# A change to a kernel

A Trainium2 kernel in Tile. Each change is traced through the code before it is run; then its result is given, and at the end why.

## The inputs

The reference program's inputs, by name, type and shape:

~~~text
x: float32 [8, 256, 256]
ctx_1024: float32 [8, 77, 256]
fside_BxS2_0: float32 [8, 77]
mask_BxS2_bk0: bool [8, 77]
g_xattn: float32 [4]
g_ffn: float32 [4]
L0_xattn_Wq: float32 [256, 256]
L0_xattn_bq: float32 [256]
L0_xattn_Wk: float32 [256, 256]
L0_xattn_bk: float32 [256]
L0_xattn_Wv: float32 [256, 256]
L0_xattn_bv: float32 [256]
L0_ffn_gate_w: float32 [8, 256]
L0_ffn_gate_bias: float32 [8]
L0_ffn_w1: float32 [8, 256, 256]
L0_ffn_w3: float32 [8, 256, 256]
L0_ffn_w2: float32 [8, 256, 256]
L0_ffn_sw1: float32 [512, 256]
L0_ffn_sw3: float32 [512, 256]
L0_ffn_sw2: float32 [256, 512]
L1_xattn_Wq: float32 [256, 256]
L1_xattn_Wk: float32 [256, 256]
L1_xattn_Wv: float32 [256, 256]
L1_xattn_Wo: float32 [256, 256]
L1_ffn_centroids: float32 [8, 256]
L1_ffn_ln_g: float32 [8, 256]
L1_ffn_ln_b: float32 [8, 256]
L1_ffn_w1: float32 [8, 256, 1024]
L1_ffn_b1: float32 [8, 1024]
L1_ffn_w2: float32 [8, 1024, 256]
L1_ffn_b2: float32 [8, 256]
L2_xattn_ln_x_g: float32 [256]
L2_xattn_ln_x_b: float32 [256]
L2_xattn_ln_l_g: float32 [256]
L2_xattn_ln_l_b: float32 [256]
L2_xattn_q_gamma: float32 [64]
L2_xattn_k_gamma: float32 [64]
L2_xattn_W_q: float32 [256, 256]
L2_xattn_W_kv: float32 [256, 512]
L2_xattn_W_out: float32 [256, 256]
L2_xattn_b_out: float32 [256]
L2_ffn_Ws1: float32 [256, 128]
L2_ffn_Ws2: float32 [128, 256]
L2_ffn_W1: float32 [8, 256, 128]
L2_ffn_W2: float32 [8, 128, 256]
L2_ffn_Wr: float32 [256, 8]
L3_xattn_Wq: float32 [256, 256]
L3_xattn_bq: float32 [256]
L3_xattn_Wkv: float32 [256, 512]
L3_xattn_bkv: float32 [512]
L3_xattn_Wp: float32 [256, 256]
L3_xattn_bp: float32 [256]
L3_ffn_Wg: float32 [256, 8]
L3_ffn_bg: float32 [8]
L3_ffn_We: float32 [8, 256, 256]
L3_ffn_be: float32 [8, 256]
~~~

## The kernel

This version passes the check below. Parts that the changes do not touch are left out, as marked.

~~~python
from contextlib import ExitStack
import concourse.bass as bass
import concourse.tile as tile
from concourse import mybir
from concourse.masks import make_identity
from concourse._compat import with_exitstack
F32 = mybir.dt.float32
F32R = mybir.dt.float32r
BF16 = mybir.dt.bfloat16
I32 = mybir.dt.int32
AF = mybir.ActivationFunctionType
ALU = mybir.AluOpType
AX = mybir.AxisListType
P = 128
B, S, S2, D = 8, 256, 77, 256
NT = B * S // P
E = 8
EPS = 1e-5
NEG = -3.0e38
# ... lines 20 to 29 stand in the diff
    ("L0_bq", 2), ("L0_bk", 2), ("L2_xg", 2), ("L2_xb", 2), ("L2_lg", 2), ("L2_lb", 2),
    ("L3_bq", 2), ("L3_bk", 2),
):
    COLS[_name] = _n
    _n += _w
NCOLS = _n
ROWS = {}
_n = 0
for _name, _w in (
    ("g", 8), ("L0_gbias", 8), ("L3_bg", 8), ("L0_bv", 256), ("L2_bout", 256), ("L2_qg", 64),
    ("L2_kg", 64), ("L3_bv", 256), ("L3_bp", 256), ("fill", NT), ("page", 2 * E * E),
    ("first", TILES2), ("wrap", NB - 1),
):
    ROWS[_name] = (_n, _n + _w)
# ... lines 44 to 52 stand in the diff
    extra = list(extra)
    works = iter(works)
    more = True
    turn = 0
    while more or live or extra:
        if more and turn % every == 0:
            new = next(works, None)
            if new is None:
                more = False
            else:
                new = new if isinstance(new, list) else [new]
                live[:0] = new[:1]
                live += new[1:]
        turn += 1
        for w in list(live):
            if next(w, "end") == "end":
                live.remove(w)
        for w in list(extra):
            if next(w, "end") == "end":
                extra.remove(w)
def once(ready, work):
# ... lines 74 to 76 left out
def f32(ap):
    return ap.bitcast(F32)
@with_exitstack
def tile_gated_blocks(ctx: ExitStack, tc: tile.TileContext, a, out):
    nc = tc.nc
    const = ctx.enter_context(tc.tile_pool(name="const", bufs=1))
    act = ctx.enter_context(tc.tile_pool(name="act", bufs=1))
    small = ctx.enter_context(tc.tile_pool(name="small", bufs=4))
    dram = ctx.enter_context(tc.tile_pool(name="dram", bufs=1, space=bass.MemoryType.DRAM))
    ps2 = ctx.enter_context(tc.tile_pool(name="ps2", bufs=3, space=bass.MemoryType.PSUM))
    ps1 = ctx.enter_context(tc.tile_pool(name="ps1", bufs=5, space=bass.MemoryType.PSUM))
    def score_bank(name):
        return ps2.tile([P, 512], F32, tag="score", name=name)
    def one_bank(name):
        return ps1.tile([P, 512], F32, tag="one", name=name)
    def T(tag, shape, name, dt=F32):
        return act.tile(shape, dt, tag=tag, bufs=BUFS[tag], name=name)
# ... lines 94 to 98 left out
    rows = const.tile([P, NROWS], F32, tag="rows", name="rows")
# ... lines 100 to 102 left out
    def after(ins, earlier, why):
        tc.add_manual_dep(
            ins, earlier.name,
            mybir.DependencyInfo(mybir.DependencyClass.Sync, mybir.DependencyReason.DATA),
            reason=why,
        )
    def weights(src, name):
# ... lines 110 to 112 left out
    ident = const.tile([P, P], F32, tag="ident", name="ident")
    make_identity(nc, ident)
    identr = const.tile([P, P], F32R, tag="identr", name="identr")
# ... lines 116 to 122 left out
    ones = const.tile([P, P], BF16, tag="ones", name="ones")
# ... lines 124 to 141 left out
    head8 = blocks(8, 16, "head8")
    head4 = const.tile([P, 4], F32, tag="head4", name="head4")
# ... lines 144 to 147 left out
    def row(name, n=P):
        lo, hi = ROWS[name]
# ... lines 150 to 154 left out
    def lower(dst, src, high):
        nc.vector.tensor_tensor(dst, src, f32(high), ALU.subtract)
    def mm3(o, pairs, last=True):
        n = len(pairs)
        for i, ((lh, ll), (rh, rl)) in enumerate(pairs):
            nc.tensor.matmul(o, lh, rh, start=(i == 0), stop=False)
            nc.tensor.matmul(o, lh, rl, start=False, stop=False)
            nc.tensor.matmul(o, ll, rh, start=False, stop=last and i == n - 1)
# ... lines 163 to 165 left out
    def normalize(src, dst, n, name, np_=P, twice=None, by_act=True, also=None):
        mv = small.tile([P, 8, 2], F32, tag="mv", name=f"mv{name}")
        for j in range(n):
            st = small.tile([P, 6], F32, tag="st", name=f"st{name}_{j}")
# ... lines 170 to 172 left out
        last = []
# ... lines 174 to 207 left out
        xn = T(tag, [P, 2, D], f"xn_{name}_{b}")
        last = normalize(lambda j: x[2 * b + j], lambda j: xn[:, j, :], 2, f"{name}_{b}")
        return xn, last[-1]
    def transposed(src, name):
        pt = one_bank(f"pt_{name}").rearrange("p (c q) -> p c q", c=2)
# ... lines 213 to 218 left out
    def two_parts(pt, name, tags=("xTh", "xTl")):
# ... lines 220 to 225 left out
        src = a[f"wattn{layer}"]
        n = src.shape[2]
        st = weights(src.rearrange("p c n -> p (c n)"), f"wst{layer}")
# ... lines 229 to 231 left out
        if layer in (1, 3):
# ... lines 233 to 243 left out
        st = T(tags[0], shape, f"cxs_{name}")
# ... lines 245 to 251 left out
        half = B * S2 // 2
# ... lines 253 to 264 left out
    def normed_out(t, av, heads, w, gate, name):
        hd = D // heads
        avv = av[:, : heads * (hd + 1)].rearrange("p (h d) -> p h d", d=hd + 1)
        rec = small.tile([P, 16, 1], F32, tag="rec", name=f"rec_{name}_{t}")
        nc.vector.reciprocal(rec[:, :heads, :], avv[:, :, hd : hd + 1])
        o = T("o", [P, D], f"o_{name}_{t}")
        nc.vector.tensor_tensor(
            o.rearrange("p (h d) -> p h d", d=hd),
            avv[:, :, :hd],
            rec[:, :heads, :].to_broadcast([P, heads, hd]),
            ALU.mult,
        )
        yield
        po = one_bank(f"po_{name}_{t}")[:, :D].rearrange("p (c q) -> p c q", c=2)
        for c in range(2):
            nc.tensor.transpose(po[:, c, :], o[:, c * P : (c + 1) * P], ident)
        oh = T("oTh", [P, 2, P], f"oTh_{name}_{t}", F32R)
        ol = T("oTl", [P, 2, P], f"oTl_{name}_{t}", F32R)
        nc.scalar.copy(oh, po)
        lower(ol, po, oh)
        yield
        py = one_bank(f"py_{name}_{t}")
        mm3(py[:, :D], list(zip(chunks((oh, ol), 0, P), chunks(w, 768, 1024))))
        add_scaled(t, py[:, :D], gate)
    def attention0(extra):
        w = attn_weights(0)
        gate = th[:, 0:1]
# ... lines 292 to 304 left out
        done = set()
        def work(b, got):
            qT = got["q"]
            ps = one_bank(f"s_L0_{b}")
            psv = ps[:, : 2 * S2].rearrange("p (j k) -> p j k", k=S2)
# ... lines 310 to 319 left out
            first = nc.vector.tensor_reduce(m[:, :2, :], psv, AX.X, ALU.max).ins
            if not cleared:
                clear(first)
            sp = T("sp", [P, 2, S2], f"sp_L0_{b}")
# ... lines 324 to 328 left out
            pT = T("pT", [S2, 2 * P], f"pT_L0_{b}")
            nc.scalar.activation(pT, pt[:S2, : 2 * P], AF.Exp)
            yield
            for j in range(2):
                t = 2 * b + j
                av = one_bank(f"av_L0_{t}")
# ... lines 335 to 343 left out
        def prepare(b, got):
            xn, _ = norm_seq(b, "A0")
            yield
            xT = two_parts(transposed(xn, f"A0_{b}"), f"A0_{b}")
            yield
            qT = got["q"] = T("a", [P, 2, 256], f"qT_L0_{b}")
            pq = one_bank(f"pq_L0_{b}").rearrange("p (c q) -> p c q", c=2)
            for c in range(2):
                mm3(pq[:, c, :], list(zip(chunks(w, c * P, (c + 1) * P), chunks(xT, 0, 256))))
                nc.vector.tensor_scalar(qT[:, c, :], pq[:, c, :], col("L0_bq", c), None, ALU.add)
        def works():
            got = [{} for _ in range(B)]
            for n in range(B + 2):
                yield ([work(n - 2, got[n - 2])] if n > 1 else []) + (
                    [prepare(n, got[n])] if n < B else []
                )
        skewed(works(), 2, extra(done))
    def key_biases():
        src = T("b", [2, B * S2], "fside")
        nc.sync.dma_start(out=src, in_=a["fside"].partition_broadcast(2))
        kb = T("b", [2, B * S2], "kb", F32R)
        part = T("b", [2, B * S2], "fside_hi")
        nc.vector.tensor_copy(kb, src)
# ... lines 367 to 379 stand in the diff
        n = B * 8 * 34
        vp = R[:, :n].rearrange("p (b g d) -> p b g d", b=B, d=34)
        vr = R[:, n : 2 * n].rearrange("p (b h d) -> p b h d", b=B, d=17)
        nc.gpsimd.memset(R[:, :n], 0.0)
        nc.gpsimd.memset(vp[:K0, :, :, 16:17], 1.0)
        nc.gpsimd.memset(vp[K0:, :, :, 33:34], 1.0)
        mask16 = last8[: 8 * K1].unsqueeze(1).to_broadcast([8 * K1, 2, 8])
        nc.gpsimd.memset(R[:, n : 2 * n], 0.0)
        def put_keys(c, cs, pk):
            h, l = (k[:, c, cs] for k in khl)
            if kbias is None:
                nc.scalar.copy(h, pk)
                lower(l, pk, h)
            else:
                nc.scalar.activation(h, pk, AF.Identity, bias=col(kbias, c))
                nc.vector.scalar_tensor_tensor(
                    l, pk, col(kbias, c), f32(h), ALU.add, ALU.subtract
# ... lines 397 to 402 stand in the diff
            mm3(pv[:, :D], list(zip(chunks(cx, 0, P), chunks(w, 512, 768))))
            mm3(pv[: 8 * K1, D:], list(zip(chunks(cx, P, CD), chunks(w, 512, 768))))
            pvp = pv[:, :D].rearrange("p (g i d) -> p g i d", i=2, d=16)
            pvr = pv[: 8 * K1, D:].rearrange("p (h d) -> p h d", d=16)
            if vbias is None:
                for i in range(2):
                    s = slice(K0 * i, K0 * (i + 1))
                    nc.scalar.copy(vp[s, b, :, 17 * i : 17 * i + 16], pvp[s, :, i, :])
            else:
                vb = row(vbias).rearrange("p (g i d) -> p g i d", i=2, d=16)
                for i in range(2):
                    s = slice(K0 * i, K0 * (i + 1))
                    nc.vector.tensor_tensor(
                        vp[s, b, :, 17 * i : 17 * i + 16], pvp[s, :, i, :], vb[s, :, i, :], ALU.add
                    )
                nc.vector.tensor_tensor(
                    pv[: 8 * K1, D:], pv[: 8 * K1, D:], row(vbias, 8 * K1), ALU.add
                )
            nc.vector.tensor_tensor(
                vr[: 8 * K1, b, :, :16].rearrange("p (c h) d -> p c h d", c=2),
                pvr.rearrange("p (c h) d -> p c h d", c=2),
                mask16.unsqueeze(3).to_broadcast([8 * K1, 2, 8, 16]), ALU.mult,
            )
            nc.gpsimd.tensor_copy(
                vr[: 8 * K1, b, :, 16:17].rearrange("p (c h) d -> p c h d", c=2),
# ... lines 428 to 507 stand in the diff
            xn, normed[b] = norm_seq(b, f"A{layer}")
# ... lines 509 to 522 stand in the diff
            q = got["q"] = (
                T("qh", [P, 2, 256], f"qh_{L}_{b}", F32R),
                T("ql", [P, 2, 256], f"ql_{L}_{b}", F32R),
            )
            pq = one_bank(f"pq_{L}_{b}").rearrange("p (c q) -> p c q", c=2)
            for c in range(2):
                mm3(pq[:, c, :], list(zip(chunks(w, c * P, (c + 1) * P), chunks(xT, 0, 256))))
            if qbias is None:
                nc.scalar.copy(q[0], pq)
                lower(q[1], pq, q[0])
            else:
                for c in range(2):
                    nc.scalar.activation(
                        q[0][:, c, :], pq[:, c, :], AF.Identity, bias=qbias[:, c : c + 1]
                    )
                    nc.vector.scalar_tensor_tensor(
# ... lines 539 to 555 stand in the diff
            nc.gpsimd.tensor_tensor(
                ss[:np_, i : i + 16], ss[:np_, i : i + 16], half_down[:np_, :], ALU.pow
            )
    def attention2():
        w = attn_weights(2)
        gate = th[:, 2:3]
        bout = row("L2_bout")
        nc.vector.tensor_scalar(bout, bout, gate, None, ALU.mult)
# ... lines 564 to 570 stand in the diff
        vc = R[:S2, B * D : B * D + B * 260].rearrange("p (b h d) -> p b h d", b=B, d=65)
        cx = T("w", [S2, B, D], "cx")
        nc.sync.dma_start(out=cx, in_=a["ctx"])
        normalize(lambda b: cx[:, b, :], lambda b: cx[:, b, :], B, "cx", S2, by_act=False)
# ... lines 575 to 577 left out
        half = B * S2 // 2
        for c in range(2):
            for n in range(2):
                pt = one_bank(f"pt_cx_{c}_{n}")
                for i in range(4):
                    nc.tensor.transpose(
                        pt[:, i * S2 : (i + 1) * S2],
                        cx[:, 4 * n + i, c * P : (c + 1) * P],
                        ident[:S2, :S2],
                    )
                nc.scalar.activation(
                    cxT[:, c, n * half : (n + 1) * half], pt[:, :half],
# ... lines 590 to 615 left out
        nk = S + S2
        done = set()
        away = []
        def prepare(b, got, fetch):
            fetch(b, normed.get(b - 2))
            yield
            xn = T("xn", [P, 2, D], f"xn_A2_{b}")
# ... lines 623 to 659 left out
            nc.vector.tensor_tensor(
                qk.rearrange("p j (h d) -> p (j h) d", d=64),
                qk.rearrange("p j (h d) -> p (j h) d", d=64),
                ss.rearrange("p j h -> p (j h)").unsqueeze(2).to_broadcast([P, 16, 64]), ALU.mult,
            )
            k = qk[:, :, D:].rearrange("p j (h d) -> p j h d", d=64)
            nc.gpsimd.tensor_tensor(
                k, k, gam.unsqueeze(1).to_broadcast([P, 2, 4, 64]), ALU.mult
            )
            qs = T("b", [P, 2, 4, P], f"qs_{b}", F32R)
            kh = T("a", [P, 2, 4, P], f"kh_{b}", F32R)
            kl = T("kdl", [P, 2, 256], f"kl_{b}", F32R)
            qv = qk[:, :, :D].rearrange("p j (g i d) -> p j g i d", i=2, d=64)
            qsv = qs.rearrange("p j (g i) d -> p j g i d", i=2)
            for i in range(2):
                hi = qsv[:, :, :, i, 64 * i : 64 * i + 64]
                nc.scalar.copy(hi, qv[:, :, :, i, :])
                nc.vector.tensor_tensor(
                    qsv[:, :, :, i, 64 - 64 * i : 128 - 64 * i], qv[:, :, :, i, :], f32(hi),
                    ALU.subtract,
                )
            for i in range(2):
                nc.scalar.copy(kh[:, :, :, 64 * i : 64 * i + 64], k)
# ... lines 683 to 689 stand in the diff
                nc.scalar.copy(ckh[:, :, 64 * i : 64 * i + 64], kb)
            nc.vector.tensor_tensor(
                ckl.rearrange("p (h d) -> p h d", d=64), kb, f32(ckh[:, :, :64]), ALU.subtract
            )
            yield
            qT = T("a", [P, 4, 256], f"qT_L2_{b}", F32R)
            for g in range(2):
                pt = one_bank(f"ptq_L2_{b}_{g}").bitcast(F32R)
                for i in range(2):
                    for j in range(2):
                        nc.tensor.transpose(
                            pt[:, i * 256 + j * P : i * 256 + (j + 1) * P],
                            qs[:, j, 2 * g + i, :], identr,
                        )
                nc.scalar.copy(
# ... lines 705 to 707 left out
            kth = T("kdh", [P, 4, nk + 1], f"kth_{b}", F32R)
            ktl = T("kdl", [P, 2, nk + 1], f"ktl_{b}", F32R)
            for h in range(6):
                pt = one_bank(f"ptk_L2_{b}_{h}").bitcast(F32R)
                i = h % 2
                for j in range(2):
                    src = kh[:, j, h, :] if h < 4 else kl[:, j, i * P : (i + 1) * P]
                    nc.tensor.transpose(pt[:, j * P : (j + 1) * P], src, identr)
                src = ckh[:, h, :] if h < 4 else ckl[:, i * P : (i + 1) * P]
                nc.tensor.transpose(pt[:, S : nk + 1], src, identr[: S2 + 1, : S2 + 1])
                nc.scalar.copy(kth[:, h, :] if h < 4 else ktl[:, i, :], f32(pt[:, : nk + 1]))
            got["a"] = qT, kth, ktl, vl
# ... lines 720 to 726 stand in the diff
                    h = 2 * c + i
                    ps = score_bank(f"s_L2_{t}_{h}")
                    r = slice(64 * i, 64 * i + 64)
                    q = qT[:, h, j * P : (j + 1) * P]
                    nc.tensor.matmul(ps[:, : nk + 1], q, kth[:, h, :], start=True, stop=False)
                    nc.tensor.matmul(
                        ps[:, : nk + 1], q[r], ktl[r, c, :], start=False, stop=True
                    )
                    nc.vector.tensor_tensor(
                        ps[:, S:nk], ps[:, S:nk], away[0][:, b, :], ALU.add
                    )
                    nc.vector.tensor_reduce(m[:, h, :], ps[:, :nk], AX.X, ALU.max)
                    nc.vector.tensor_scalar(
# ... lines 740 to 746 stand in the diff
                for h in range(4):
                    nc.tensor.transpose(
# ... lines 749 to 755 stand in the diff
            av = one_bank(f"av_L2_{t}")
            for h in range(4):
# ... lines 758 to 764 stand in the diff
                    )
                if h == 1:
                    yield
            yield from normed_out(t, av, 4, w, gate, "L2")
            done.add(t)
        normed = {}
        def works(fetch):
            got = [{} for _ in range(B)]
            for n in range(B + 2):
                new = [prepare(n, got[n], fetch)] if n < B else []
                yield ([work(2 * n - 4, got[n - 2])] if n > 1 else []) + new
                yield [work(2 * n - 3, got[n - 2])] if n > 1 else []
        def run(fetch, extra):
            kept = T("sp", [P, B, S2], "kept", mybir.dt.uint8)
            nc.sync.dma_start(
                out=kept.rearrange("p b k -> p (b k)"), in_=a["mask"].partition_broadcast(P)
            )
            away.append(T("w", [P, B, S2], "away"))
            nc.vector.tensor_scalar(away[0], kept, 1.0, -NEG, ALU.subtract, ALU.mult)
            skewed(works(fetch), 2, extra(done))
        return run
    def rt(name, n=E, nt=TB, bufs=None):
        tag = "route" if n == E else "gate" if name.startswith("gate") else "route1"
        bufs = {"route": 14, "gate": 2 * NB, "route1": 10}[tag]
        return small.tile([P, nt, n], F32, tag=tag, bufs=bufs, name=name)
# ... lines 790 to 816 left out
    def two_best(s, name):
        best1, hot1 = first_best(s, f"{name}_1")
        rest = rt(f"rest_{name}", nt=s.shape[1])
# ... lines 820 to 834 left out
    class Slots:
        def __init__(self, ntiles, name):
            self.n, self.name = ntiles, name
            self.hb = small.tile([P, NT, E], BF16, tag="hb", bufs=1, name=f"hb_{name}")
            self.has = small.tile([P, NB + 1, E], F32, tag="has", bufs=1, name=f"has_{name}")
# ... lines 840 to 844 left out
            self.new = small.tile([P, NB, E], F32, tag="new", bufs=1, name=f"new_{name}")
# ... lines 846 to 938 left out
    class Places:
# ... lines 940 to 975 left out
        def gather(self, b, pos, behind):
            n = min(self.n, (b // 2 + 1) * TB * len(pos[0]) + E - 1)
            for k in range(len(pos[0])):
                for t in (2 * b, 2 * b + 1):
                    ins = nc.gpsimd.indirect_dma_start(
# ... lines 981 to 990 left out
                    if behind is not None:
                        tc.add_manual_dep(
# ... lines 993 to 996 left out
                            reason="earlier sequences come first",
                        )
        def run(self, pos, eid, srcs, work, late=False):
            def works():
                for i in range(self.n):
                    if i % 4 == 0:
                        n = min(4, self.n - i)
                        xt = self.tiles(i, n)
                        yt = T("sp", [P, 4, D], f"yt_{self.name}_{i}")
                    e = nc.sync.value_load(eid[0:1, i : i + 1], min_val=0, max_val=E - 1)
                    w = [
                        weights(src[bass.ds(e, 1), :, :].rearrange("o p f -> p (o f)"),
                                f"w{k}_{self.name}_{i}")
                        for k, src in enumerate(srcs)
                    ]
                    one = self.one(work, i, xt[:, i % 4, :], w, e, yt, i % 4, n, i - i % 4)
                    yield [iter(()), one] if late else one
            skewed(works())
            return lambda b, behind=None: self.gather(b, pos, behind)
        def one(self, work, i, xt, w, e, yt, j, n, i0):
# ... lines 1017 to 1033 left out
    def halves_of_two(name):
        both = [
# ... lines 1036 to 1040 left out
        return lambda b: both[b // 4][:, b % 4]
    def when_done(done, k):
        return lambda: all(t in done for t in range(k * TB, (k + 1) * TB))
    def gates_of(hots, scores, scale, name):
        gates = []
        for c, hot in enumerate(hots):
# ... lines 1047 to 1049 left out
            nc.vector.tensor_reduce(g, prod, AX.X, ALU.add)
            nc.vector.tensor_scalar(g, g, scale, None, ALU.mult)
            gates.append(g)
        return gates
    def routes(route, done, first=()):
        def each():
            yield from first
            for k in range(NB):
                yield from once(when_done(done, k), route(k))
        return [each()]
    def shareds(shared, got):
        for b in range(B):
# ... lines 1062 to 1078 stand in the diff
        got = [{} for _ in range(B)]
        normed = []
        def route(k):
            if not normed:
                normed.append(halves_of_two("F0"))
            xns = []
            logits = rt(f"logits0_{k}", nt=TB)
            for b in (2 * k, 2 * k + 1):
                xn = normed[0](b)
                normalize(lambda j: x[2 * b + j], lambda j: xn[:, j, :D], 2, f"F0_{b}")
                xns.append(xn)
                yield
                pt = transposed(xn, f"F0_{b}")
                xT = plain_features(pt, f"F0_{b}")
                got[b]["x"] = two_parts(pt, f"F0_{b}", ("fTh", "fTl"))
# ... lines 1094 to 1141 left out
        def extra(done):
            return routes(route, done, shared_weights()) + [shareds(shared, got)]
        def run(before):
            eid = slots.experts()
            attend = before()
            fetch = places.run(pos, eid, [a["w0"]], work)
            return lambda extra: attend(fetch, extra)
        def work(name, pt, w, e, y, gate):
            xT = plain_tokens(pt, name)
            yield
            w = w[0]
            w13 = w[:, :1024].rearrange("p (i c f) -> p i c f", i=2, c=2)
            w2 = w[:, 1024:1536].rearrange("p (f d) -> p f d", d=D)
            pu = one_bank(f"pu_{name}")
            puv = pu.rearrange("p (i f q) -> p i f q", i=2, f=2)
            for i in range(2):
                for f in range(2):
                    for dc in range(2):
                        nc.tensor.matmul(
                            puv[:, i, f, :], w13[:, i, dc, f * P : (f + 1) * P], xT[:, dc, :],
                            start=(dc == 0), stop=(dc == 1),
                        )
            h = T("oTl", [P, 2, P], f"h_{name}")
            nc.scalar.activation(h, puv[:, 0], AF.Silu)
            nc.vector.tensor_tensor(h, h, puv[:, 1], ALU.mult)
            yield
            py = one_bank(f"py_{name}")
            for f in range(2):
                nc.tensor.matmul(
                    py[:, :D], h[:, f, :], w2[:, f, :], start=(f == 0), stop=(f == 1)
                )
            nc.vector.tensor_scalar(y, py[:, :D], gate, None, ALU.mult)
# ... lines 1174 to 1190 left out
        places = Places(TILES1, "F1")
# ... lines 1192 to 1223 left out
        def extra(done):
            return routes(route, done)
# ... lines 1226 to 1267 left out
    def experts2():
# ... lines 1269 to 1279 left out
        places = Places(TILES1, "F2")
        slots = Slots(TILES1, "F2")
        pos = []
        got = [{} for _ in range(B)]
# ... lines 1284 to 1348 left out
        def extra(done):
            return routes(route, done, shared_weights()) + [shareds(shared, got)]
        def run(before):
            eid = slots.experts()
            attend = before()
            fetch = places.run(pos, eid, [a["w2"]], work)
            return lambda extra: attend(fetch, extra)
        def work(name, pt, w, e, y, gate):
            xT = plain_tokens(pt, name)
            yield
            w = w[0]
            pu = one_bank(f"pu_{name}")
            for dc in range(2):
                nc.tensor.matmul(
                    pu[:, :P], w[:, dc * P : (dc + 1) * P], xT[:, dc, :],
                    start=(dc == 0), stop=(dc == 1),
                )
            h = T("oTl", [P, P], f"h_{name}")
            square_relu(h, pu[:, :P])
            yield
            py = one_bank(f"py_{name}")
            nc.tensor.matmul(py[:, :D], h, w[:, 256:512], start=True, stop=True)
            nc.vector.tensor_scalar(y, py[:, :D], gate, None, ALU.mult)
        return extra, run
    def experts3():
        tg = th[:, 7:8]
        w3 = []
        def split_weights(c):
            wh = T("w", [P, 2048], f"w3h_{c}", F32R)
            wl = T("w", [P, 2048], f"w3l_{c}", F32R)
            for lo in (0, 1024):
                st = T("a", [P, 1024], f"w3_{c}_{lo}")
# ... lines 1381 to 1385 left out
        def work(b):
            name = f"F3_{b}"
            xn, _ = norm_seq(b, "F3", "a")
# ... lines 1389 to 1424 left out
        def extra(done):
            def pipeline():
                for c in range(2):
                    yield from split_weights(c)
                live = []
                b, turn = 0, 4
                while b < B or live:
                    if b < B and turn >= 4 and {2 * b, 2 * b + 1} <= done:
                        live.append(work(b))
                        b += 1
                        turn = 0
                    turn += 1
                    for w in list(live):
                        if next(w, "end") == "end":
                            live.remove(w)
                    yield
            return [pipeline()]
        return extra
    for t in range(2, NT):
        nc.scalar.dma_start(out=x[t], in_=x_in[t])
    gatew = const.tile([P, 4, 2, E], F32, tag="gatew", name="gatew")
    nc.scalar.dma_start(out=gatew, in_=a["gatew"])
    ebias = const.tile([E, D], F32, tag="ebias", name="ebias")
    nc.scalar.dma_start(out=ebias, in_=a["ebias"])
    scratch = [
        dram.tile([TILES2 * P, n], F32, tag=f"scratch{i}", name=f"scratch{i}")
# ... lines 1451 to 1456 stand in the diff
        cleared.append(
            nc.sync.dma_start(
                out=scratch[0].rearrange("(n p) d -> p n d", p=P),
                in_=zeros.unsqueeze(1).to_broadcast([P, TILES2, D + 1]),
# ... lines 1461 to 1466 stand in the diff
        bq = const.tile([P, 2], F32, tag="bq", name="bq3")
        bq_in = cols[:, COLS["L3_bq"] : COLS["L3_bq"] + 2]
        nc.vector.tensor_scalar(bq, bq_in, 0.25, None, ALU.mult)
        return attention16(3, th[:, 3:4], "L3_bk", "L3_bv", bq, None, bp)
    extra, run = experts0()
    attention0(extra)
    attend = run(lambda: attention16(1, th[:, 1:2], None, None, None, key_biases(), None))
    extra, run = experts1()
    attend(extra)
    attend = run(attention2)
    extra, run = experts2()
    attend(extra)
    attend = run(layer3)
    attend(experts3())
def _layout(i):
    import numpy as np
    def split(w):
        return w.reshape(-1, P, w.shape[-1]).transpose(1, 0, 2)
    def flat(*ws):
        return np.concatenate([split(w).reshape(P, -1) for w in ws], axis=1)
    def features(v):
        return v.reshape(-1, P).T
    a = {}
    a["x"] = i["x"]
    ctx = i["ctx_1024"]
# ... lines 1492 to 1499 stand in the diff
    bkv = i["L3_xattn_bkv"].reshape(16, 2, 16)
    for layer, ws in enumerate(
        (
            (i["L0_xattn_Wq"].T, i["L0_xattn_Wk"].T, i["L0_xattn_Wv"].T),
            tuple(i[f"L1_xattn_W{n}"].T for n in "qkvo"),
            (i["L2_xattn_W_q"], i["L2_xattn_W_kv"], i["L2_xattn_W_out"]),
            (
                i["L3_xattn_Wq"], kv[:, :, 0].reshape(D, D), kv[:, :, 1].reshape(D, D),
# ... lines 1508 to 1510 left out
    ):
        a[f"wattn{layer}"] = split(np.concatenate(ws, axis=1))
    a["gatew"] = np.stack(
# ... lines 1514 to 1519 left out
        axis=1,
# ... lines 1521 to 1529 left out
    a["w1"] = np.stack(
        [
            np.concatenate(
# ... lines 1533 to 1536 left out
                axis=1,
# ... lines 1538 to 1557 left out
    rows = {
# ... lines 1559 to 1568 left out
        "page": P * np.concatenate(
            [np.triu(np.ones((E, E), np.float32), 1), np.tril(np.ones((E, E), np.float32), -1)],
            axis=1,
# ... lines 1572 to 1596 left out
~~~

## The check

Each version is built for the chip and then run in the instruction-level simulator with its race detector on. The run must end, and the outputs must be finite and agree with the reference within bounds. A version can fail by a data race, a semaphore race, a deadlock, NaN or inf, wrong values, a read of memory that it has not written, or a refusal by the build. The simulator fills memory that was never written with NaN and refuses most reads of bytes that still belong to an earlier tile. Tile gives a tile its slot at its first write; tiles of one tag take their slots in the order in which the code first writes them, while other ready work may be reordered; a deadlock over slots is found when the kernel is built. The race detector takes semaphore waits and drains, with what follows from them, as order. Queue order serves between TensorE's matmuls and transposes, except in the row-tile case below; on another engine it does not order a compute instruction's write after an earlier compute instruction's read, whatever the distance. It also counts as data races, when nothing orders them, two engines on one PSUM bank and 32-partition quadrant, reads included; two matmuls from different row tiles of one tiling mode into one bank and quadrant; and two Pool instructions in which different Q7 cores both read or both write the same 16 partitions, the cores being counted from each operand's start partition. A wait on an engine's compute instruction covers its earlier compute instructions. Most reads of SBUF or PSUM bytes last written under another tensor's name are refused, padding included.

## Change 1, to the kernel above

~~~diff
--- before.py
+++ after.py
@@ -20,10 +20,12 @@
 K0 = 64
 K1 = S2 - K0
 CD = 2 * K0 + 8 * K1
+KR = 70
 TILES1 = NT + E - 1
 TILES2 = 2 * NT + E - 1
 NB = 4
 TB = NT // NB
+LEAD = 7
 COLS = {}
 _n = 0
 for _name, _w in (
@@ -44,9 +46,9 @@
     _n += _w
 NROWS = _n
 BUFS = {
-    "fTh": 2, "fTl": 2, "fx": 1, "xn": 2, "xTh": 2, "xTl": 2, "qh": 2, "ql": 2, "kdh": 2, "kdl": 2, "sp": 2, "pT": 2,
+    "fTh": 2, "fTl": 2, "fx": 1, "xn": 2, "xTh": 1, "xTl": 1, "qh": 2, "ql": 2, "kdh": 2, "kdl": 2, "sp": 2, "pT": 2,
     "a": 2, "b": 3, "w": 4, "wah": 1, "wal": 1, "R": 1, "o": 2, "oTh": 2, "oTl": 2,
-    "kb": 2,
+    "kb": 2, "QS": 2,
 }
 def skewed(works, every=1, extra=()):
     live = []
@@ -367,13 +369,11 @@
         nc.vector.tensor_scalar(part, f32(kb), ident[:2, 0:1], None, ALU.mult)
         nc.vector.tensor_tensor(src, src, f32(kb), ALU.subtract)
         nc.vector.scalar_tensor_tensor(kb, src, ident[:2, 1:2], part, ALU.mult, ALU.add)
-        both = const.tile([2, P], F32R, tag="both", name="both")
-        nc.vector.tensor_copy(both, ones[:2])
-        return both, kb
+        return kb
     def attention16(layer, gate, kbias, vbias, qbias, key_bias, out_bias):
         L = f"L{layer}"
         w = attn_weights(layer)
-        R = T("R", [P, 6144], f"R_{L}")
+        R = T("R", [P, 4352], f"R_{L}")
         khl = [
             T("b", [P, 2, B * S2], f"k{i}_{L}", F32R) for i in range(2)
         ]
@@ -397,6 +397,31 @@
                 )
         tags = ("pT", "sp", "kdh")
         context_keys(w, tags, put_keys, L)
+        stored = []
+        for part, k in enumerate(khl):
+            for i in range(4):
+                for r in range(2):
+                    lo = 32 * part + 16 * r
+                    src = f32(k[32 * i + 16 * r : 32 * i + 16 * r + 16])
+                    dst = keys[0][lo : lo + 16, 2 * i : 2 * i + 2, :, r, :]
+                    stored.append(
+                        nc.sync.dma_start(
+                            out=dst.rearrange("p c b k -> p (c b) k"), in_=src.rearrange("p c (b k) -> p (c b) k", k=S2)
+                        ).ins
+                    )
+        if key_bias is not None:
+            rows_ = keys[0][64:66]
+            src = f32(key_bias).rearrange("p (b k) -> p b k", k=S2)
+            two = [nc.sync.dma_start(out=rows_[:, 0, :, r, :], in_=src).ins for r in range(2)]
+            rows_ = rows_.rearrange("p u b r k -> p u (b r k)")
+            rest = nc.sync.dma_start(
+                out=rows_[:, 1:, :], in_=rows_[:, 0:1, :].to_broadcast([2, 7, B * 2 * S2])
+            ).ins
+            stored += two + [rest]
+        for i, ins in enumerate(stored[:16]):
+            if i:
+                tc.declare_no_dep(ins, group=f"stored_{L}", reason="places differ")
+            tc.add_to_no_dep_group(f"stored_{L}", ins)
         for b in range(B):
             cx = context_parts(a["ctxd"][b], [P, 2, CD], tags, f"{L}_{b}")
             pv = one_bank(f"pv_{L}_{b}")
@@ -428,80 +453,98 @@
                 mask16.unsqueeze(3),
             )
         done = set()
-        def block_keys(b):
-            kd = []
-            for tag, k in zip(("kdh", "kdl"), khl):
-                d = T(tag, [P, 2, 4, S2], f"{tag}_{L}_{b}", F32R)
-                nc.gpsimd.tensor_tensor(
-                    d,
-                    f32(k[:, :, b * S2 : (b + 1) * S2]).unsqueeze(2).to_broadcast([P, 2, 4, S2]),
-                    head4.unsqueeze(1).unsqueeze(3).to_broadcast([P, 2, 4, S2]),
-                    ALU.mult,
-                )
-                kd.append(d.rearrange("p c h k -> p c (h k)"))
-            return kd
-        def work(t, got):
-            q, kd = got["q"], got["kd"]
-            b, j = t // 2, t % 2
-            sp = T("sp", [P, 16 * S2], f"sp_{L}_{t}")
-            first = sp[:, : 16 * K0].rearrange("p (h k) -> p h k", k=K0)
-            last = sp[:, 16 * K0 :].rearrange("p (h k) -> p h k", k=K1)
-            m = small.tile([P, 16, 1], F32, tag="m", name=f"m_{L}_{t}")
+        ones_row = const.tile([2, 256], F32R, tag="one", name=f"one{layer}")
+        nc.vector.tensor_scalar(
+            ones_row, rows[:2, :256], 0.0, 0.0 if key_bias is None else 1.0, ALU.mult, ALU.add
+        )
+        def work(b, got):
+            qh, ql = got["q"]
+            qs, ks, kl = got["s"]
+            m = small.tile([P, 2, 2, 8], F32, tag="m2", bufs=2, name=f"m_{L}_{b}")
+            mm = small.tile([P, 2, 2, 16], F32R, tag="mm", bufs=2, name=f"mm_{L}_{b}")
+            n = 96 if key_bias is None else 98
+            for j in range(2):
+                for u0 in (0, 3, 6):
+                    nu = min(3, 8 - u0)
+                    ps = score_bank(f"s_{L}_{b}_{j}_{u0}")[:, : nu * 2 * S2]
+                    for u in range(nu):
+                        nc.tensor.matmul(
+                            ps[:, u * 2 * S2 : (u + 1) * 2 * S2],
+                            qs[:n, u0 + u, j * P : (j + 1) * P],
+                            ks[:n, u0 + u, :],
+                            start=True, stop=True,
+                        )
+                    nc.vector.tensor_reduce(
+                        m[:, j, :, u0 : u0 + nu].rearrange("p r u -> p u r"),
+                        ps.rearrange("p (u r k) -> p u r k", r=2, k=S2), AX.X, ALU.max,
+                    )
+                yield
+            mv = m.rearrange("p j r u -> p j (r u)")
+            nc.vector.tensor_copy(mm[:, :, 0, :], mv)
+            lower(mm[:, :, 1, :], mv, mm[:, :, 0, :])
+            yield
+            pm = one_bank(f"pm_{L}_{b}").bitcast(F32R)
+            for j in range(2):
+                nc.tensor.transpose(
+                    pm[:32, j * P : (j + 1) * P], mm[:, j].rearrange("p i h -> p (i h)"), identr
+                )
+            mT = T("kb", [32, 256], f"mT_{L}_{b}", F32R)
+            nc.scalar.copy(mT, f32(pm[:32, :256]))
+            nc.scalar.dma_start(out=f32(qs[98:102]), in_=f32(mT))
+            yield
+            pl = T("sp", [8 * K1, 2, 256], f"pl_{L}_{b}")
+            ps = score_bank(f"sl_{L}_{b}")
             for c in range(2):
-                for h in range(2):
-                    ps = score_bank(f"s_{L}_{t}_{c}_{h}")[:, : 4 * S2]
-                    r = slice(h * 64, (h + 1) * 64)
-                    mm3(
-                        ps,
-                        [(tuple(p[r, c, j * P : (j + 1) * P] for p in q),
-                          tuple(k[r, c, :] for k in kd))],
-                        last=key_bias is None,
-                    )
-                    if key_bias is not None:
-                        nc.tensor.matmul(ps, key_bias[0], got["kb"], start=False, stop=True)
-                    psv = ps.rearrange("p (h k) -> p h k", k=S2)
-                    hs = slice(8 * c + 4 * h, 8 * c + 4 * h + 4)
-                    nc.vector.tensor_reduce(m[:, hs, :], psv, AX.X, ALU.max)
-                    nc.vector.tensor_tensor(
-                        first[:, hs, :], psv[:, :, :K0], m[:, hs, :].to_broadcast([P, 4, K0]),
-                        ALU.subtract,
-                    )
-                    nc.vector.tensor_tensor(
-                        last[:, hs, :], psv[:, :, K0:], m[:, hs, :].to_broadcast([P, 4, K1]),
-                        ALU.subtract,
+                p = ps[: 8 * K1, 256 * c : 256 * (c + 1)]
+                nc.tensor.matmul(p, kl[:, 0, c, :], qh[:, c, :], start=True, stop=False)
+                nc.tensor.matmul(p, kl[:, 0, c, :], ql[:, c, :], start=False, stop=False)
+                nc.tensor.matmul(p, kl[:, 1, c, :], qh[:, c, :], start=False, stop=False)
+                if key_bias is not None:
+                    nc.tensor.matmul(p, got["kb"], ones_row, start=False, stop=False)
+                nc.tensor.matmul(p, less[:, c, :], mT, start=False, stop=True)
+            nc.scalar.activation(pl.rearrange("p c q -> p (c q)"), ps[: 8 * K1, :], AF.Exp)
+            yield
+            av = [one_bank(f"av_{L}_{2 * b + j}") for j in range(2)]
+            for half in range(2):
+                pT = T("pT", [P, 4, 256], f"pT_{L}_{b}_{half}")
+                for i in range(2):
+                    ps = score_bank(f"st_{L}_{b}_{half}_{i}")
+                    for n in range(2):
+                        u = 2 * (2 * i + n) + half
+                        nc.tensor.matmul(
+                            ps[:, 256 * n : 256 * (n + 1)], ks[: KR + 32, u, K1 : K1 + P],
+                            qs[: KR + 32, u, :], start=True, stop=True,
+                        )
+                    nc.scalar.activation(
+                        pT[:, 2 * i : 2 * i + 2, :].rearrange("p u q -> p (u q)"), ps, AF.Exp
+                    )
+                for j in range(2):
+                    nc.tensor.matmul(
+                        av[j][:, 136 * half : 136 * (half + 1)], pl[:, half, j * P : (j + 1) * P],
+                        vr[: 8 * K1, b, 8 * half : 8 * half + 8, :].rearrange("p h d -> p (h d)"),
+                        start=True, stop=True,
                     )
                 yield
-            pT = T("pT", [P, 10, P], f"pT_{L}_{t}")
-            for g in range(3):
-                n = 4 if g < 2 else 2
-                k = P if g < 2 else 8 * K1
-                pt = one_bank(f"spt_{L}_{t}_{g}")
-                for i in range(n):
-                    lo = 512 * g + i * k
-                    nc.tensor.transpose(pt[:k, i * P : (i + 1) * P], sp[:, lo : lo + k], ident)
-                nc.scalar.activation(
-                    pT[:k, 4 * g : 4 * g + n, :].rearrange("p h q -> p (h q)"),
-                    pt[:k, : n * P], AF.Exp,
-                )
-                if g != 1:
+                for j in range(2):
+                    for i in range(4):
+                        g = 4 * half + i
+                        nc.tensor.matmul(
+                            av[j][:, 34 * g : 34 * (g + 1)], pT[:, i, j * P : (j + 1) * P],
+                            vp[:, b, g, :], start=False, stop=True, skip_group_check=True,
+                        )
+                if half == 0:
                     yield
-            av = one_bank(f"av_{L}_{t}")
-            for c in range(2):
-                nc.tensor.matmul(
-                    av[:, 136 * c : 136 * (c + 1)],
-                    pT[: 8 * K1, 8 + c, :],
-                    vr[: 8 * K1, b, 8 * c : 8 * c + 8, :].rearrange("p h d -> p (h d)"),
-                    start=True, stop=True,
-                )
-                for g in range(4 * c, 4 * c + 4):
-                    nc.tensor.matmul(
-                        av[:, 34 * g : 34 * (g + 1)], pT[:, g, :], vp[:, b, g, :],
-                        start=False, stop=True, skip_group_check=True,
-                    )
-                if c == 0:
-                    yield
-            yield from normed_out(t, av, 16, w, gate, L)
-            done.add(t)
+            yield
+            outs = [normed_out(2 * b + j, av[j], 16, w, gate, L) for j in range(2)]
+            for o in outs:
+                next(o)
+            yield
+            for o in outs:
+                next(o)
+            yield
+            for j, o in enumerate(outs):
+                next(o, None)
+                done.add(2 * b + j)
         def prepare(b, got, fetch):
             fetch(b, normed.get(b - 2))
             yield
@@ -509,14 +552,6 @@
             if out_bias is not None:
                 for t in (2 * b, 2 * b + 1):
                     nc.gpsimd.tensor_tensor(x[t], x[t], out_bias, ALU.add)
-            got["kd"] = block_keys(b)
-            if key_bias is not None:
-                kb = got["kb"] = T("kb", [2, 4 * S2], f"kb_{L}_{b}", F32R)
-                nc.gpsimd.tensor_copy(
-                    kb.rearrange("p (h k) -> p h k", k=S2),
-                    f32(key_bias[1][:, b * S2 : (b + 1) * S2]).unsqueeze(1)
-                    .to_broadcast([2, 4, S2]),
-                )
             yield
             xT = two_parts(transposed(xn, f"A{layer}_{b}"), f"A{layer}_{b}")
             yield
@@ -539,17 +574,62 @@
                         q[1][:, c, :], pq[:, c, :], qbias[:, c : c + 1], f32(q[0][:, c, :]),
                         ALU.add, ALU.subtract,
                     )
+            kept = dram.tile([4, 2, 32, 2, 256], F32, tag=f"q{b}", name=f"qd_{L}_{b}")
+            for part in range(2):
+                nc.sync.dma_start(
+                    out=kept.rearrange("i k r c n -> k i r c n")[1 - part], in_=f32(q[part])
+                )
+            yield
+            qs = T("QS", [KR + 32, 8, 256], f"qs_{L}_{b}", F32R)
+            ks = T("kdh", [KR + 32, 8, 2 * S2], f"ks_{L}_{b}", F32R)
+            for dst, src in (((32, 32 + KR), (0, KR)), ((0, 32), (0, 32))):
+                ins = nc.sync.dma_start(
+                    out=f32(ks[dst[0] : dst[1]]),
+                    in_=keys[0][src[0] : src[1], :, b].rearrange("p u r k -> p u (r k)"),
+                ).ins
+                for w_ in stored:
+                    after(ins, w_, "all keys are stored")
+            qd = kept.rearrange("i k r c n -> (k r) i c n")
+            qv = f32(qs).rearrange("p (i c) n -> p i c n", c=2)
+            nc.sync.dma_start(out=qv[:64], in_=qd)
+            nc.sync.dma_start(out=qv[64:96], in_=qd[32:])
+            nc.sync.dma_start(
+                out=f32(qs[96:98]), in_=f32(ones_row).unsqueeze(1).to_broadcast([2, 8, 256])
+            )
+            kl = T("kdl", [P, 2, 2, 8 * K1], f"kl_{L}_{b}", F32R)
+            if key_bias is not None:
+                kb = got["kb"] = small.tile(
+                    [2, 8 * K1], F32R, tag="kbl", bufs=2, name=f"kb_{L}_{b}"
+                )
+            for r in range(2):
+                lasts = slice(b * S2 + K0 * r, b * S2 + K0 * r + K1)
+                for part, k in enumerate(khl):
+                    nc.gpsimd.tensor_tensor(
+                        kl[:, part].rearrange("p c (i r k) -> p c i r k", r=2, k=K1)[:, :, :, r],
+                        f32(k[:, :, lasts]).unsqueeze(2).to_broadcast([P, 2, 4, K1]),
+                        head8.rearrange("p (i r) -> p i r", r=2)[:, :, r].unsqueeze(1)
+                        .unsqueeze(3).to_broadcast([P, 2, 4, K1]), ALU.mult,
+                    )
+                if key_bias is not None:
+                    nc.gpsimd.tensor_copy(
+                        kb.rearrange("p (i r k) -> p i r k", r=2, k=K1)[:, :, r],
+                        f32(key_bias[:, lasts]).unsqueeze(1).to_broadcast([2, 4, K1]),
+                    )
+            got["s"] = qs, ks, kl
         normed = {}
         def works(fetch):
             got = [{} for _ in range(B)]
-            yield [prepare(0, got[0], fetch)]
-            yield []
-            for b in range(B):
-                yield [work(2 * b, got[b])] + [
-                    prepare(b + 1, g, fetch) for g in got[b + 1 : b + 2]
-                ]
-                yield [work(2 * b + 1, got[b])]
-        return lambda fetch, extra: skewed(works(fetch), 2, extra(done))
+            for r in range(LEAD + 4 * B):
+                n = r - LEAD
+                new = []
+                if n >= 0 and n % 4 == 0:
+                    new.append(work(n // 4, got[n // 4]))
+                else:
+                    new.append(iter(()))
+                if r % 4 == 0 and r // 4 < B:
+                    new.append(prepare(r // 4, got[r // 4], fetch))
+                yield new
+        return lambda fetch, extra: skewed(works(fetch), 1, extra(done))
     def rms_scales(ss, np_, n):
         nc.gpsimd.tensor_scalar(ss[:np_, :n], ss[:np_, :n], 1.0 / 64.0, 1e-16, ALU.mult, ALU.max)
         for i in range(0, n, 16):
@@ -564,7 +644,7 @@
         gam = const.tile([P, 1, 64], F32, tag="gam", name="gam")
         nc.vector.tensor_tensor(gam[:, 0, :], row("L2_qg"), row("L2_kg"), ALU.mult)
         nc.vector.tensor_scalar(gam, gam, 0.125, None, ALU.mult)
-        R = T("R", [P, 6144], "R_L2")
+        R = T("R", [P, 4352], "R_L2")
         kcz = R[: S2 + 1, : B * D].rearrange("p (b d) -> p b d", b=B)
         nc.gpsimd.memset(kcz[64:], 0.0)
         kc = kcz[:S2]
@@ -683,7 +763,7 @@
             nc.vector.tensor_tensor(
                 kl.rearrange("p j (h d) -> p j h d", d=64), k, f32(kh[:, :, :, :64]), ALU.subtract
             )
-            ckh = T("oTh", [S2 + 1, 4, P], f"ckh_{b}", F32R)
+            ckh = T("sp", [S2 + 1, 4, P], f"ckh_{b}", F32R)
             ckl = T("oTl", [S2 + 1, 256], f"ckl_{b}", F32R)
             kb = kcz[:, b, :].rearrange("p (h d) -> p h d", d=64)
             for i in range(2):
@@ -720,7 +800,7 @@
         def work(t, got):
             qT, kth, ktl, vl = got["a"]
             b, j = t // 2, t % 2
-            sp = T("sp", [P, 4, nk], f"sp_L2_{t}")
+            sp = T("QS", [P, 4, nk], f"sp_L2_{t}")
             m = small.tile([P, 16, 1], F32, tag="m", name=f"m_L2_{t}")
             for c in range(2):
                 for i in range(2):
@@ -740,7 +820,7 @@
                         sp[:, h, :], ps[:, :nk], m[:, h, :], None, ALU.subtract
                     )
                 yield
-            pT = T("pT", [P, 3, 4, P], f"pT_L2_{t}")
+            pTs = [T("pT", [P, 2, 4, P], f"pT_L2_{t}"), T("sp", [S2, 1, 4, P], f"pTc_L2_{t}")]
             parts = ((0, P), (P, P), (S, S2))
             for ck, (k0, kn) in enumerate(parts):
                 pt = one_bank(f"spt_L2_{t}_{ck}")
@@ -749,7 +829,7 @@
                         pt[:kn, h * P : (h + 1) * P], sp[:, h, k0 : k0 + kn], ident
                     )
                 nc.scalar.activation(
-                    pT[:kn, ck].rearrange("p h q -> p (h q)"), pt[:kn, :], AF.Exp
+                    pTs[ck // 2][:kn, ck % 2].rearrange("p h q -> p (h q)"), pt[:kn, :], AF.Exp
                 )
                 if ck:
                     yield
@@ -758,7 +838,7 @@
                 for ck, (k0, kn) in enumerate(parts):
                     nc.tensor.matmul(
                         av[:, h * 65 : (h + 1) * 65],
-                        pT[:kn, ck, h, :],
+                        pTs[ck // 2][:kn, ck % 2, h, :],
                         vc[:, b, h, :] if ck == 2 else vl[:, ck, h, :],
                         start=(ck == 0),
                         stop=(ck == 2),
@@ -1062,17 +1142,21 @@
             yield from once(lambda: "x" in got[b], shared(b))
     def experts0():
         tg = th[:, 4:5]
-        ws = T("R", [P, 6144], "w0s", F32R)
-        wsh, wsl = ws[:, :3072], ws[:, 3072:]
+        ws = (T("R", [P, 4096], "w0s", F32R), T("QS", [P, 2048], "w0sl", F32R))
+        wsh = ws[0][:, :3072]
         def shared_weights():
             for lo, hi in ((0, 2048), (2048, 3072)):
                 st = weights(a["w0s"][:, lo:hi], f"w0s_{lo}")
                 nc.scalar.copy(wsh[:, lo:hi], st[:, : hi - lo])
-                lower(wsl[:, lo:hi], st[:, : hi - lo], wsh[:, lo:hi])
+                lower(
+                    ws[0][:, 3072:] if lo else ws[1], st[:, : hi - lo], wsh[:, lo:hi]
+                )
                 yield
-        def part(lo, hi, c):
-            return [p[:, lo:hi].rearrange("p (c f) -> p c f", c=c) for p in (wsh, wsl)]
-        w1, w3, w2 = part(0, 1024, 2), part(1024, 2048, 2), part(2048, 3072, 4)
+        def part(h, l, c):
+            return [p.rearrange("p (c f) -> p c f", c=c) for p in (h, l)]
+        w1 = part(wsh[:, :1024], ws[1][:, :1024], 2)
+        w3 = part(wsh[:, 1024:2048], ws[1][:, 1024:], 2)
+        w2 = part(wsh[:, 2048:], ws[0][:, 3072:], 4)
         places = Places(TILES2, "F0")
         slots = Slots(TILES2, "F0")
         pos = []
@@ -1451,6 +1535,11 @@
         for i, n in enumerate((D + 1, D))
     ]
     cleared = []
+    keys = []
+    less = const.tile([32, 2, 8 * K1], F32R, tag="less", name="less")
+    raw = T("kb", [32, 2, 8 * K1], "less_raw")
+    nc.scalar.dma_start(out=raw, in_=a["less"])
+    nc.vector.tensor_copy(less, raw)
     def clear(first):
         zeros = T("kb", [P, D + 1], "zeros")
         nc.gpsimd.memset(zeros, 0.0)
@@ -1461,6 +1550,17 @@
             ).ins
         )
         after(cleared[0], first, "not before the weights and the context")
+        keys.append(dram.tile([KR, 8, B, 2, S2], F32, tag="keys", name="keys"))
+        ins = nc.sync.dma_start(
+            out=keys[0][:64].rearrange("p u b r k -> p (u b) (r k)"),
+            in_=zeros[:64, : 2 * S2].unsqueeze(1).to_broadcast([64, 8 * B, 2 * S2]),
+        ).ins
+        after(ins, first, "not before the weights and the context")
+        ins = nc.sync.dma_start(
+            out=keys[0][66:].rearrange("p u b r k -> p (u b) (r k)"),
+            in_=a["heads"].unsqueeze(1).to_broadcast([4, 8 * B, 2 * S2]),
+        ).ins
+        after(ins, first, "not before the weights and the context")
     def layer3():
         bp = row("L3_bp")
         nc.vector.tensor_scalar(bp, bp, th[:, 3:4], None, ALU.mult)
@@ -1492,8 +1592,18 @@
     a["ctx"] = ctx.transpose(1, 0, 2)
     a["ctxT"] = split(ctx.reshape(B * S2, D).T)
     cT = ctx.transpose(0, 2, 1)
-    cT = np.concatenate([cT[:, :, :K0]] * 2 + [cT[:, :, K0:]] * 8, axis=2)
+    cT = np.concatenate(
+        [cT[:, :, K1:], cT[:, :, :K0]] + [cT[:, :, :K1], cT[:, :, K0:]] * 4, axis=2
+    )
     a["ctxd"] = np.stack([split(c) for c in cT])
+    heads = np.zeros((2, 2, 2, S2), np.float32)
+    less = np.zeros((2, 2, 8, 2, 8, K1), np.float32)
+    for r in range(2):
+        heads[:, r, r] = -1.0
+        for u in range(8):
+            less[:, r, u, u % 2, 2 * (u // 2) + r] = -1.0
+    a["heads"] = heads.reshape(4, 2 * S2)
+    a["less"] = less.reshape(32, 2, 8 * K1)
     a["mask"] = i["mask_BxS2_bk0"].reshape(-1)
     a["fside"] = i["fside_BxS2_0"].reshape(-1)
     kv = i["L3_xattn_Wkv"].reshape(D, 16, 2, 16)
~~~

### Trace

1. Hunks in order.
 - Constants: KR=70, LEAD=7.
 - BUFS: xTh/xTl drop to 1, QS is added with 2.
 - `key_biases` returns kb only.
 - attention16: R shrinks to 4352; khl is stored in DRAM `keys`; `work` handles one sequence, with new tiles m2, mm, mT (kb), pl (sp), pT and two av banks.
 - prepare: q goes through DRAM `kept`; QS and kdh are loaded, kdl and kbl are filled by Pool.
 - works: step 1 with lead 7.
 - L2: R shrinks, ckh moves to sp, sp moves to QS, pT is split.
 - experts0: the low weights are split between R and QS.
 - Top level: `less`, then zeros and `heads` written into keys.
 - Host: ctxd is reordered, `heads` and `less` are added.

2. Key rows. `lo = 32 * part + 16 * r`, pair index `2 * i : 2 * i + 2`, so u=2i+c. For part 0, i 0, r 0: rows 0:16, u 0:2, half r=0, from k partitions 0:16. For the last, part 1, i 3, r 1: rows 48:64, u 6:8, from partitions 112:128. `p c b k -> p (c b) k` merges because the c stride 8·154 is eight b strides. The opposite half of each row stays zero, and the zeros DMA covers `keys[0][:64]`. Rows 66:70 come from heads. Rows 64:66 are written in layer 1: u=0 by two DMAs, u 1..7 by `rest`. All 70 rows exist before layer 1 loads them.

3. Layer 3 has key_bias None. Rows 64:66 still hold layer 1 values, which are finite. ones_row is then 0·rows+0, and qs[96:98] is zero, so the bias vanishes. The maximum uses n=96. No stale term remains.

4. Do q and k rows pair correctly? `[1 - part]` puts q high at k=1 and low at k=0. `(k r)` gives qs rows 0:32 low, 32:64 high, and 64:96 high again. ks rows 0:32 are keys 0:32 (high). Rows 32:102 are keys 0:70: high, low, bias, heads. The products are low·high, high·high, high·low: the same three as mm3. qs rows 96:98 come from ones_row and 98:102 from mT. All 102 rows are written, and the first matmuls read only 96 or 98.

5. Maxima. m is (j r u); mm puts high in i=0 and low in i=1; the transpose gives partition 16i+8r+u. `qs[98:102]` as (row, u) in flat order is row 98+2i+r, index u, which agrees. heads[i,r,r]=-1 subtracts the right half. less[i,r,u,u%2,2(u//2)+r] selects head 8c+2i'+r, and its row reshape is again 16i+8r+u. The out shape is [4,8,256] and the in shape [32,256]: both 8192 elements. The `kept` store likewise pairs [4,32,2,256] with [128,2,256]. Whether the builder accepts equal counts with different shapes is not printed, and the Trainium skill does not say. It remains a residual risk.

6. Key order on partitions. `ks[..., K1 : K1 + P]` takes columns 13..140: half 0 keys 13..76 (64), then half 1 keys 0..63. ctxd begins with `cT[:, :, K1:], cT[:, :, :K0]`, the same. The remainder is keys 0..12 for even heads and 64..76 for odd. kl uses `b * S2 + K0 * r` for 13 columns, and ctxd repeats `[:K1], [K0:]` four times. Values and probabilities therefore agree. vp index g=4·half+i and u=2(2i+n)+half name the same head pair.

7. PSUM. Three u's take 462 columns, the last pass 308; both fit. In `sl`, c=0 stops before the c=1 start clears bits. In av, half 0's vp matmuls precede half 1's start, so its clear does no harm, and each half's start sets the bits of its own 136 columns over all four quadrants. The K=2 and K=32 matmuls in `sl` both start at row 0, so no two different row tiles of one mode meet there. Reductions and activations on the bank depend on the matmuls through the tile.

8. One-bank slots. A work has 12 steps: av is first written in step 6 and last read in step 10. Work b+1 reaches step 6 in the round of work b's step 10 and is placed ahead of it. So four av banks are held out of five. Work b's o then needs only the o slots, freed by the po of b-1, which is earlier. pm and po are transient. Step 11 of b leaves two av banks of b+1, so py finds room.

9. ks and qs have two slots. Prepare b+2 reaches its loads at round 4b+12; ks(b) is last read in step 8, round 4b+14. The loads wait. Does work b need anything behind them? Between those rounds stand, among others, work b+1 steps 2 to 4 and work b steps 6 to 8, using score, pT, kb and one tiles among others, none fed by ks(b+2). Work b+2 starts at 4b+15. A delay, not a cycle. q(b+2) is written at round 4b+11, when work b reads q(b) for the last time, in front of it.

10. Other tags. xTh with one buffer: written in step 3, read in step 4, and the next sequence is four rounds later. mT and pl last at most a few steps. Two normed_out generators take both oTh and oTl slots until py, which needs only a bank. The experts3 body is left out, so its holding of banks is unseen. In L2, ckh in sp may wait on kdh, which work 2b-3's scores free; those need QS, not sp.

11. DRAM order. Zeros and stored meet in `keys`; each ks load has `after(ins, w_, ...)` for all 19 stores. The no-dep group covers only the 16 disjoint stores. Are layer 3's stores ordered after layer 1's loads? Each load was awaited by a TensorE matmul, and khl of layer 3 comes from later matmuls, so that chain orders them. Whether grouped stores keep their edge to the zeros lies in tracker code not printed.

12. Operands. DMAs use f32 on both sides, so no cast arises on SP or ACT, where the Trainium skill's DMA page allows none. A start at element 13 meets the 4-byte alignment of the SBUF page. Counts 154, 128 and 104 are even. The new Pool operands start at partition 0. A reduce with a [P,u,2] output from [P,u,2,77] has matching counts.

13. Sizes. R: 2·2176=4352 exactly; L2 needs 4128; w0s 3072+1024=4096. The low weights split 2048/1024, and `part` reads them at those places. Space: QS adds 16384 bytes and small tiles about 3 KiB; R gives back 7168, xT 4096, pT 2432, oTh 2048, sp 672, kb 384. Net growth is around 2.5 KiB, and the total cannot be formed.

14. Weighing: rows, head order, slots and bits all agree. The riskiest new access is the mT write into `qs[98:102]` between two sets of matmul reads; the rows come from `nc.scalar.dma_start(out=f32(qs[98:102]), in_=f32(mT))`, so the edge to the later reads follows, while the first matmuls read other rows of the tile. Left over are the DMA shapes, the no-dep group and unseen bodies. The forecast is a pass.

Verdict before the run: it passes the check (chance of passing: 68 in 100).

### Result

The version passed the check.

## Why change 1 passed

A near version produced NaN or inf:

~~~text
NonfiniteError: keys_359 has 17248 nan elements, 100%
~~~

From that version to this one:

~~~diff
--- before.py
+++ after.py
@@ -418,8 +418,6 @@
                 out=rows_[:, 1:, :], in_=rows_[:, 0:1, :].to_broadcast([2, 7, B * 2 * S2])
             ).ins
-            for ins in two:
-                after(rest, ins, "what it copies")
             stored += two + [rest]
-        for i, ins in enumerate(stored):
+        for i, ins in enumerate(stored[:16]):
             if i:
                 tc.declare_no_dep(ins, group=f"stored_{L}", reason="places differ")
@@ -511,28 +509,24 @@
                 pT = T("pT", [P, 4, 256], f"pT_{L}_{b}_{half}")
                 for i in range(2):
-                    u0 = 4 * half + 2 * i
-                    ps = score_bank(f"st_{L}_{b}_{u0}")
-                    for u in range(2):
+                    ps = score_bank(f"st_{L}_{b}_{half}_{i}")
+                    for n in range(2):
+                        u = 2 * (2 * i + n) + half
                         nc.tensor.matmul(
-                            ps[:, 256 * u : 256 * (u + 1)], ks[: KR + 32, u0 + u, K1 : K1 + P],
-                            qs[: KR + 32, u0 + u, :], start=True, stop=True,
+                            ps[:, 256 * n : 256 * (n + 1)], ks[: KR + 32, u, K1 : K1 + P],
+                            qs[: KR + 32, u, :], start=True, stop=True,
                         )
                     nc.scalar.activation(
                         pT[:, 2 * i : 2 * i + 2, :].rearrange("p u q -> p (u q)"), ps, AF.Exp
                     )
-                if half == 0:
-                    for j in range(2):
-                        for c in range(2):
-                            nc.tensor.matmul(
-                                av[j][:, 136 * c : 136 * (c + 1)],
-                                pl[:, c, j * P : (j + 1) * P],
-                                vr[: 8 * K1, b, 8 * c : 8 * c + 8, :].rearrange("p h d -> p (h d)"),
-                                start=True, stop=True,
-                            )
+                for j in range(2):
+                    nc.tensor.matmul(
+                        av[j][:, 136 * half : 136 * (half + 1)], pl[:, half, j * P : (j + 1) * P],
+                        vr[: 8 * K1, b, 8 * half : 8 * half + 8, :].rearrange("p h d -> p (h d)"),
+                        start=True, stop=True,
+                    )
                 yield
                 for j in range(2):
                     for i in range(4):
-                        u = 4 * half + i
-                        g = 4 * (u % 2) + u // 2
+                        g = 4 * half + i
                         nc.tensor.matmul(
                             av[j][:, 34 * g : 34 * (g + 1)], pT[:, i, j * P : (j + 1) * P],
~~~

The easiest break is the copy inside `keys`. The two DMAs in `two` fill rows 64:66 at u=0, and `rest` reads that slice to fill u 1..7. The Trainium skill's DMA page says two DMAs on one queue are not ordered: a dependent DMA needs a wait on the first one's completion. Issuing all three from `nc.sync` therefore orders nothing.

`for i, ins in enumerate(stored[:16]):` keeps it right. The first 16 entries (2 parts × 4 × 2) write separate places. `two` and `rest` stay outside the no-dep group, so Tile's own tracking orders them.

The near version put all 19 entries in the group. Its message reports 17248 NaN elements, 100%, which is exactly the broadcast read of `rest`: 2 rows × 7 copies × 1232. Nothing in its source had been written. The `after(rest, ins, "what it copies")` edges stood there and did not help. Likely the group declaration cancelled them; that mechanism is in builder code not printed.

The deciding rule, that a no-dep group must not hold a writer and its reader, comes from the code and the message.

On a chip. No chip run of this version is shown, and a pass in the simulator leaves that open.

The trace in hindsight. The forecast was right. Step 11 decided most of it: it saw that the group held only 16 disjoint stores. Yet it asked only about those stores' order against the zeros and against layer 1's loads, not about `two` and `rest`. Step 2 noted "u=0 by two DMAs, u 1..7 by `rest`" without asking what orders that read, so the real risk was only partly closed.

One false count, in step 11: "for all 19 stores". That holds for layer 1; in layer 3 `key_bias` is None and `stored` has 16.

The pass settles the DMA shapes doubted in step 5 and, for this check, the zeros edge of step 11. Step 10 rested on the left-out experts3 body, and step 13 formed no space total; the build accepted both.

To carry over. When a change exempts a list of DMAs from dependency tracking, check every pair in the list for one that reads what another writes, and do not count on a manual edge between members to survive.
